# Expert-region pad rows: the dynamic pad stores between routing and the MoE tile loop, divided between two DMA-issuing engines

A Trainium2 kernel in raw Bass, reviewed for correctness before it was run.

## The reference

~~~python
import numpy as np
import jax
import jax.numpy as jnp
def _softmax(x, axis=-1):
    return jax.nn.softmax(x, axis=axis)
def _gelu(x):
    return jax.nn.gelu(x, approximate=True)
def _silu(x):
    return jax.nn.silu(x)
def _sigmoid(x):
    return jax.nn.sigmoid(x)
def _layernorm(x, axis=-1, eps=1e-05):
    m = jnp.mean(x, axis=axis, keepdims=True)
    v = jnp.var(x, axis=axis, keepdims=True)
    return (x - m) / jnp.sqrt(v + eps)
def _scatter_add(tgt, idx, src, axis=0):
    return tgt.at[idx].add(src)
def _segment_sum(src, seg, n):
    return jax.ops.segment_sum(src, seg, n)
kernel_name = 'mk_seq_preln_d1_jaxref_r8_34f60e'
def setup_inputs(seed: int=0):
    np.random.seed(seed)
    _w = jnp.asarray
    def _L0_attn_setup():
        import jax, jax.numpy as jnp
        import numpy as np
        EPS = 1e-05
        NUM_HEADS = 16
        FEATURE_DIM = 16
        CHUNK = 64
        def _phi(x):
            f = x.shape[-1]
            return (x[..., :, None] * x[..., None, :]).reshape(*x.shape[:-1], f * f)
        key = jax.random.key(seed)
        ks = jax.random.split(key, 5)
        b, l, d = (4, 256, 128)
        h, f = (NUM_HEADS, FEATURE_DIM)
        hd = d // h
        scale = 0.02
        return {'hidden_states': jax.random.normal(ks[0], (b, l, d), jnp.float32), 'Wq': jax.random.normal(ks[1], (d, h * f), jnp.float32) * scale, 'Wk': jax.random.normal(ks[2], (d, h * f), jnp.float32) * scale, 'Wv': jax.random.normal(ks[3], (d, h * hd), jnp.float32) * scale, 'Wo': jax.random.normal(ks[4], (h * hd, d), jnp.float32) * scale}
    _L0_attn_in = _L0_attn_setup()
    def _L0_ffn_setup():
        import jax, jax.numpy as jnp
        import numpy as np
        B, S, D, E, K = (4, 256, 128, 8, 2)
        H = 4 * D
        key = jax.random.key(seed)
        ks = jax.random.split(key, 4)
        sc = lambda n: 1.0 / np.sqrt(n)
        return {'x': jax.random.normal(ks[0], (B, S, D), jnp.float32), 'gate_w': jax.random.normal(ks[1], (D, E), jnp.float32) * sc(D), 'gate_b': jnp.zeros((E,), jnp.float32), 'w1': jax.random.normal(ks[2], (E, D, H), jnp.float32) * sc(D), 'b1': jnp.zeros((E, H), jnp.float32), 'w2': jax.random.normal(ks[3], (E, H, D), jnp.float32) * sc(H), 'b2': jnp.zeros((E, D), jnp.float32)}
    _L0_ffn_in = _L0_ffn_setup()
    _d = {'L0_attn_hidden_states': _L0_attn_in['hidden_states'], 'L0_attn_Wq': _L0_attn_in['Wq'], 'L0_attn_Wk': _L0_attn_in['Wk'], 'L0_attn_Wv': _L0_attn_in['Wv'], 'L0_attn_Wo': _L0_attn_in['Wo'], 'L0_ffn_gate_w': _L0_ffn_in['gate_w'], 'L0_ffn_gate_b': _L0_ffn_in['gate_b'], 'L0_ffn_w1': _L0_ffn_in['w1'], 'L0_ffn_b1': _L0_ffn_in['b1'], 'L0_ffn_w2': _L0_ffn_in['w2'], 'L0_ffn_b2': _L0_ffn_in['b2']}
    _x0 = _d['L0_attn_hidden_states']
    _d['L0_attn_hidden_states'] = jax.random.normal(jax.random.fold_in(jax.random.key(seed), 1), (16, 256, 128), dtype=_x0.dtype)
    del _x0
    return _d
def reference(L0_attn_hidden_states, L0_attn_Wq, L0_attn_Wk, L0_attn_Wv, L0_attn_Wo, L0_ffn_gate_w, L0_ffn_gate_b, L0_ffn_w1, L0_ffn_b1, L0_ffn_w2, L0_ffn_b2):
    def _L0_attn_ref(hidden_states, Wq, Wk, Wv, Wo):
        import jax, jax.numpy as jnp
        import numpy as np
        EPS = 1e-05
        NUM_HEADS = 16
        FEATURE_DIM = 16
        CHUNK = 64
        def _phi(x):
            f = x.shape[-1]
            return (x[..., :, None] * x[..., None, :]).reshape(*x.shape[:-1], f * f)
        b, l, d = hidden_states.shape
        h, f = (NUM_HEADS, FEATURE_DIM)
        hd = d // h
        q = (hidden_states @ Wq).reshape(b, l, h, f).transpose(0, 2, 1, 3)
        k = (hidden_states @ Wk).reshape(b, l, h, f).transpose(0, 2, 1, 3)
        v = (hidden_states @ Wv).reshape(b, l, h, hd).transpose(0, 2, 1, 3)
        q = q * f ** (-0.5)
        n = l // CHUNK
        qc = q.reshape(b, h, n, CHUNK, f)
        kc = k.reshape(b, h, n, CHUNK, f)
        vc = v.reshape(b, h, n, CHUNK, hd)
        phi_q = _phi(qc)
        phi_k = _phi(kc)
        mask = jnp.tril(jnp.ones((CHUNK, CHUNK), dtype=q.dtype))
        def step(carry, inp):
            S, z = carry
            pq, pk, qi, ki, vi = inp
            inter_o = jnp.einsum('bhcf,bhfd->bhcd', pq, S)
            inter_z = jnp.einsum('bhcf,bhf->bhc', pq, z)
            A = jnp.einsum('bhcf,bhsf->bhcs', qi, ki) ** 2 * mask
            intra_o = jnp.einsum('bhcs,bhsd->bhcd', A, vi)
            intra_z = A.sum(-1)
            o = (inter_o + intra_o) / (inter_z + intra_z + EPS)[..., None]
            S = S + jnp.einsum('bhcf,bhcd->bhfd', pk, vi)
            z = z + pk.sum(2)
            return ((S, z), o)
        f2 = f * f
        S0 = jnp.zeros((b, h, f2, hd), q.dtype)
        z0 = jnp.zeros((b, h, f2), q.dtype)
        xs = (jnp.moveaxis(phi_q, 2, 0), jnp.moveaxis(phi_k, 2, 0), jnp.moveaxis(qc, 2, 0), jnp.moveaxis(kc, 2, 0), jnp.moveaxis(vc, 2, 0))
        _, o = jax.lax.scan(step, (S0, z0), xs)
        o = jnp.moveaxis(o, 0, 2).reshape(b, h, l, hd)
        o = o.transpose(0, 2, 1, 3).reshape(b, l, h * hd)
        return o @ Wo
    def _L0_ffn_ref(x, gate_w, gate_b, w1, b1, w2, b2):
        import jax, jax.numpy as jnp
        import numpy as np
        B, S, D, E, K = (4, 256, 128, 8, 2)
        H = 4 * D
        Bx, Sx, Dx = x.shape
        n_exp = w1.shape[0]
        logits = jnp.einsum('bsd,de->bse', x, gate_w) + gate_b
        scores = jax.nn.softmax(logits, axis=-1)
        topk_s, topk_i = jax.lax.top_k(scores, K)
        onehot = jax.nn.one_hot(topk_i, n_exp, dtype=scores.dtype)
        dispatch = jnp.einsum('bske,bsk->bse', onehot, topk_s)
        xf = x.reshape(-1, Dx)
        wf = dispatch.reshape(-1, n_exp)
        out = jnp.zeros_like(xf)
        for i in range(n_exp):
            wi = wf[:, i:i + 1]
            h = jax.nn.relu(xf * wi @ w1[i] + b1[i])
            y = h @ w2[i] + b2[i]
            out = jnp.where(wi > 0, y, out)
        return out.reshape(Bx, Sx, Dx)
    x = L0_attn_hidden_states
    x = x + _L0_attn_ref(_layernorm(x, axis=-1), L0_attn_Wq, L0_attn_Wk, L0_attn_Wv, L0_attn_Wo)
    x = x + _L0_ffn_ref(_layernorm(x, axis=-1), L0_ffn_gate_w, L0_ffn_gate_b, L0_ffn_w1, L0_ffn_b1, L0_ffn_w2, L0_ffn_b2)
    return x
_drawn_inputs = setup_inputs
def setup_inputs(seed=0):
    import zlib
    import numpy as np
    out = dict(_drawn_inputs(seed))
    spreads = {'L0_ffn_gate_b': (0.0, 0.1), 'L0_ffn_b1': (0.0, 0.1), 'L0_ffn_b2': (0.0, 0.1)}
    factors = {}
    for name, (base, spread) in spreads.items():
        noise = np.random.default_rng([zlib.crc32(name.encode()), seed]).standard_normal(out[name].shape)
        drawn = base * np.exp(spread * noise) if base else spread * noise
        out[name] = jnp.asarray(drawn.astype(out[name].dtype))
    for name, factor in factors.items():
        out[name] = (out[name] * factor).astype(out[name].dtype)
    return out
~~~

## The kernel before

This version passed the check below.

Parts that the change does not touch are left out, as marked.

~~~python
import numpy as np
import concourse.bass as bass
from concourse import mybir
from contextlib import ExitStack
class Turn:
    def __init__(self, n, lap, slot):
        self.n, self.lap, self.slot = n, lap, slot
def turn(offset, ring, total, lap=None):
    if lap is None:
        return Turn(offset, offset // ring, offset % ring) if 0 <= offset < total else None
    return Turn(lap * ring + offset, lap + offset // ring, offset % ring)
def after(engine, semaphore, count):
    if not (isinstance(count, int) and count <= 0):
        engine.wait_ge(semaphore, count)
def wait_apart(engine, semaphore, count, met):
    if not isinstance(count, int):
        count = engine.to_reg(count)
    engine.wait_ge(*met)
    engine.wait_ge(semaphore, count)
def attention_moe_kernel(nc, x, Wq, Wk, Wv, Wo, gate_w, gate_b, w1, b1, w2, b2, out):
    fp32 = mybir.dt.float32
    bf16 = mybir.dt.bfloat16
    i32 = mybir.dt.int32
    ALU = mybir.AluOpType
    ACT = mybir.ActivationFunctionType
    AX = mybir.AxisListType
    NB, L, D = x.shape
    P = 128
    NTK = L // P
    H, F, HD = 16, 16, 8
    E, _, FF = w1.shape
    FC = FF // P
    TOK = NB * L
    LN_EPS = 1e-5
    ATT_EPS = 1e-5
    TINY = 1e-30
    Q_SCALE = float(F) ** -0.5
    HG = P // F
    NG = H // HG
    PARTS = 3
    K_SLOTS = (0, 0, 0, 1, 1, 2)
    Q_SLOTS = (0, 1, 2, 0, 1, 0)
    SLOTS = len(K_SLOTS)
    KS = SLOTS * F
    GROUPS = 4
    GH = H // GROUPS
    STRIP = 32
    SUB = 16
    REGION = TOK + P
    ROWW = 2 * D + 4
    IDCOL = 2 * D
    NOWHERE = TOK
    TILES = TOK // P + E - 1
    RING = 4
    region = nc.dram_tensor("expert_rows", (E * REGION + P, ROWW), fp32, kind="Internal").ap()
    scratch = nc.dram_tensor("qk_parts", (2, 2, PARTS, H, F, L), bf16, kind="Internal").ap()
    ctx = ExitStack()
    with ctx:
        def sb(name, shape, dt=fp32):
            return ctx.enter_context(nc.sbuf_tensor(name, shape, dt))
        def sem(name):
            return ctx.enter_context(nc.semaphore(name))
# ... lines 63 to 81 left out
        base = sb("base", [P, E])
        pad_rows = sb("pad_rows", [P, ROWW])
        tile_i = sb("tile_i", [1, TILES], i32)
        tile_no = sb("tile_no", [1, TILES])
# ... lines 86 to 103 left out
        row = [sb(f"row{i}", [P, NTK, ROWW]) for i in range(2)]
        stats2 = sb("stats2", [P, NTK, 6])
        mv2 = sb("mv2", [P, NTK, 2])
        ve2 = sb("ve2", [P, NTK])
        rstd2 = sb("rstd2", [P, NTK])
        x2n = [sb(f"x2n{i}", [P, NTK, D]) for i in range(2)]
        x2nT = sb("x2nT", [P, L])
        logit = sb("logit", [P, NTK, E])
        top = sb("top", [P, NTK])
        shifted = sb("shifted", [P, NTK, E])
        expo = sb("expo", [P, NTK, E])
        esum = sb("esum", [P, NTK])
        rsum = sb("rsum", [P, NTK])
        score = sb("score", [P, NTK, E])
        gap = sb("gap", [P, NTK, E, E])
        ahead = sb("ahead", [P, NTK, E, E])
        rank = sb("rank", [P, NTK, E])
        key0 = sb("key0", [P, NTK, E])
        key = sb("key", [P, NTK, E])
        chosen = sb("chosen", [P, NTK])
        onehot = sb("onehot", [P, NTK, E], bf16)
        picked = sb("picked", [P, NTK, E])
        weight = sb("weight", [P, NTK])
        place = sb("place", [P, NTK, E])
        placed = sb("placed", [P, NTK, E])
        nth = sb("nth", [P, NTK])
        slot_i = [sb(f"slot_i{i}", [P, NTK], i32) for i in range(2)]
        count = sb("count", [1, E])
        count_i = sb("count_i", [1, E], i32)
        ntile_f = sb("ntile_f", [1, E])
        ntile_i = sb("ntile_i", [1, E], i32)
        cum = [sb(f"cum{i}", [1, E]) for i in range(4)]
        passed = sb("passed", [1, TILES, E])
        tile_e = sb("tile_e", [1, TILES])
        passed_c = sb("passed_c", [1, TILES, E])
        first = sb("first", [1, TILES])
        local = sb("local", [1, TILES])
        e_row = sb("e_row", [1, TILES])
        t_row = sb("t_row", [1, TILES])
        row_i = sb("row_i", [1, TILES], i32)
        expert_i = sb("expert_i", [1, TILES], i32)
        xr = [sb(f"xr{i}", [P, ROWW]) for i in range(RING)]
        xwT = [sb(f"xwT{i}", [P, P]) for i in range(2)]
        hb = [sb(f"hb{i}", [P, FF]) for i in range(2)]
        hT = [sb(f"hT{i}", [P, FF]) for i in range(2)]
        x2b = [sb(f"x2b{i}", [P, D]) for i in range(2)]
        token_of = [sb(f"token_of{i}", [P, 1], i32) for i in range(RING)]
        y_sb = [sb(f"y_sb{i}", [P, D]) for i in range(RING)]
        bank = [ctx.enter_context(nc.psum_tensor(f"bank{i}", [P, 512], fp32)) for i in range(8)]
        score_bank = bank[0:3]
        av_bank = bank[3:5]
        prefix_bank = av_bank[1]
        p5, p6, p7 = bank[5], bank[6], bank[7]
        up_bank = bank[0:2]
        xw_bank = bank[2]
        hT_bank = bank[3:5]
        down_bank = bank[5:7]
        attn_w = sem("attn_w")
        moe_w = sem("moe_w")
        pads_in = sem("pads_in")
        pool_const = sem("pool_const")
        pool_step = sem("pool_step")
        dve_const = sem("dve_const")
        x_ln_in = [sem(f"x_ln_in{i}") for i in range(2)]
        x_res_in = [sem(f"x_res_in{i}") for i in range(2)]
        ln1_step = sem("ln1_step")
        ln1_stats = sem("ln1_stats")
        ln1_var = sem("ln1_var")
        ln1_rstd = sem("ln1_rstd")
        xn_ready = sem("xn_ready")
        tn_done = sem("tn_done")
        xnT_ready = sem("xnT_ready")
        proj_done = [sem("q_done"), sem("k_done")]
        high_ready = [sem("q_high"), sem("k_high")]
        rest_ready = [sem("q_rest"), sem("k_rest")]
        mid_ready = [sem("q_mid"), sem("k_mid")]
        low_ready = [sem("q_low"), sem("k_low")]
        parts_out = [sem(f"parts_out{i}") for i in range(2)]
        stack_in = [sem(f"stack_in{i}") for i in range(2)]
        v_done = sem("v_done")
        v_ready = sem("v_ready")
        scored = sem("scored")
        squared = sem("squared")
        masked = sem("masked")
        av_done = sem("av_done")
        u_ready = sem("u_ready")
        tu_done = sem("tu_done")
        den_step = sem("den_step")
        o_ready = sem("o_ready")
        to_done = sem("to_done")
        oT_ready = sem("oT_ready")
        wo_done = sem("wo_done")
        x2_ready = sem("x2_ready")
        ln2_step = sem("ln2_step")
        ln2_stats = sem("ln2_stats")
        ln2_var = sem("ln2_var")
        ln2_rstd = sem("ln2_rstd")
        x2n_ready = sem("x2n_ready")
        tx_done = sem("tx_done")
        x2nT_ready = sem("x2nT_ready")
        gate_done = sem("gate_done")
        logit_ready = sem("logit_ready")
        gap_ready = sem("gap_ready")
        top_ready = sem("top_ready")
        shifted_ready = sem("shifted_ready")
        expo_ready = sem("expo_ready")
        route_step = sem("route_step")
        onehot_ready = sem("onehot_ready")
        prefix_done = sem("prefix_done")
        prefix_read = sem("prefix_read")
        row_ready = sem("row_ready")
        rows_out = [sem(f"rows_out{i}") for i in range(2)]
        table_step = sem("table_step")
        counts_ready = sem("counts_ready")
        table_ready = sem("table_ready")
        xr_in = [sem(f"xr_in{i}") for i in range(RING)]
        xwt_done = sem("xwt_done")
        xwT_ready = sem("xwT_ready")
        up_done = sem("up_done")
        hb_ready = sem("hb_ready")
        ht_done = sem("ht_done")
        hT_ready = sem("hT_ready")
        down_done = sem("down_done")
        x2b_ready = sem("x2b_ready")
        y_ready = sem("y_ready")
        y_out = [sem(f"y_out{i}") for i in range(RING)]
        ROUTE_STEPS = 12
        consts = (pool_const, 2)
        ATTN_WEIGHTS = 6 * 16
        MOE_WEIGHTS = 4 * 16
        PERIODS = NB + 5
        LOOP_FROM, LOOP_LAPS = 5, (NB - 7) // 2
        def periods(engine, period):
            def item_at(p, lap=None):
                return lambda lag, total=NB: turn(p - lag, 2, total, lap)
            for p in range(-1, LOOP_FROM):
                period(item_at(p))
            with engine.Fori(0, LOOP_LAPS) as lap:
                for p in range(LOOP_FROM, LOOP_FROM + 2):
                    period(item_at(p, lap))
            for p in range(LOOP_FROM + 2 * LOOP_LAPS, PERIODS):
                period(item_at(p))
        def upto(count):
            return min(count, NB) if isinstance(count, int) else count
        def steps(engine, step):
            def item_at(s, lap=None):
                return lambda lag: turn(s - lag, RING, TILES, lap)
            laps = (TILES - 3 - RING) // RING
            for s in range(RING):
                step(item_at(s))
            with engine.Fori(0, laps) as lap:
                for s in range(RING, 2 * RING):
                    step(item_at(s, lap))
            for s in range(RING + RING * laps, TILES + 2):
                step(item_at(s))
        block = ctx.enter_context(nc.Block())
        @block.sync
        def _(sp):
            def load_stacks(b):
                after(sp, parts_out[b.slot], 32 * (b.lap + 1))
                after(sp, scored, 12 * (b.n - 1))
                for o, slots in ((0, Q_SLOTS), (1, K_SLOTS)):
                    for s, part in enumerate(slots):
                        sp.dma_start(stack[o][b.slot][F * s:F * (s + 1), :, :],
                                     scratch[b.slot, o, part].rearrange("h f t -> f h t")
                                     ).then_inc(stack_in[b.slot], 16)
            def load_x(b):
                after(sp, xn_ready, b.n - 1)
                sp.dma_start(x_ln[b.slot][:, :, :], x_tiles(b)).then_inc(x_ln_in[b.slot], 16)
            def load_residual(b):
                after(sp, x2_ready, b.n - 1)
                sp.dma_start(x_res[b.slot][:, :, :], x_tiles(b)).then_inc(x_res_in[b.slot], 16)
            def x_tiles(b):
                return x[bass.ds(b.n, 1)].rearrange("a (j p) d -> p (a j) d", p=P)
            def store_parts(b, o):
                wait_apart(sp, low_ready[o], b.n + 1, consts)
                if o == 0:
                    after(sp, stack_in[b.slot], 16 * 2 * SLOTS * b.lap)
                sp.dma_start(scratch[b.slot, o].rearrange("a (g h) f t -> (h f) a g t", g=NG),
                             parts[o][b.slot][:, :, :].rearrange("p a (g t) -> p a g t", g=NG)
                             ).then_inc(parts_out[b.slot], 16)
            for dst, src in ((wq_sb, Wq), (wk_sb, Wk), (wv_sb, Wv), (wo_sb, Wo), (gw_sb, gate_w)):
                if dst is wq_sb:
                    load_x(turn(0, 2, NB))
                sp.dma_start(dst[:, :], src).then_inc(attn_w, 16)
            sp.dma_start(gb_sb[:, :], gate_b.partition_broadcast(P)).then_inc(attn_w, 16)
            def period(at):
                if (b := at(1)):
                    load_stacks(b)
                if (b := at(-2)):
                    load_x(b)
                if (b := at(3)):
                    load_residual(b)
                if (b := at(0)):
                    store_parts(b, 0)
                    store_parts(b, 1)
            periods(sp, period)
            sp.wait_ge(counts_ready, 1)
            sp.wait_ge(pool_const, 1)
            for e in range(E):
                n = sp.value_load(count_i[0:1, e:e + 1], min_val=0, max_val=TOK)
                sp.dma_start(region[bass.ds(n + e * REGION, P), :], pad_rows[:, :]).then_inc(pads_in, 16)
            for i in range(2):
                sp.wait_ge(rows_out[i], 16 * NTK * (NB // 2))
            sp.wait_ge(pads_in, 16 * (E + 1))
            sp.wait_ge(table_ready, 1)
            def load_tile(t):
                after(sp, xwt_done, t.n - RING + 1)
                after(sp, x2b_ready, t.n - RING + 1)
                at_row = sp.value_load(row_i[0:1, bass.ds(t.n, 1)], min_val=0, max_val=E * REGION)
                sp.dma_start(xr[t.slot][:, :], region[bass.ds(at_row, P), :]).then_inc(xr_in[t.slot], 16)
            for s in range(RING):
                load_tile(turn(s, RING, TILES))
            with sp.Fori(0, TILES // RING - 1) as lap:
                for s in range(RING, 2 * RING):
                    load_tile(turn(s, RING, TILES, lap))
            for s in range(TILES // RING * RING, TILES):
                load_tile(turn(s, RING, TILES))
            for i in range(RING):
                sp.wait_ge(y_out[i], 16 * ((TILES - 1 - i) // RING + 1))
        @block.scalar
        def _(act):
            act.wait_ge(pool_const, 1)
            act.dma_start(region[E * REGION:E * REGION + P, :], pad_rows[:, :]).then_inc(pads_in, 16)
            def load_experts(p):
                if p == 1:
                    act.dma_start(w1_sb[:, :].rearrange("p (e n) -> p e n", e=E),
                                  w1.rearrange("e d n -> d e n")).then_inc(moe_w, 16)
                if p == 2:
                    act.dma_start(w2_sb[:, :].rearrange("p (e c n) -> p e c n", e=E, c=FC),
                                  w2.rearrange("e (c f) n -> f e c n", c=FC)).then_inc(moe_w, 16)
                if p == 3:
                    act.dma_start(b1_sb[:, :], b1.rearrange("e n -> (e n)").partition_broadcast(P)
                                  ).then_inc(moe_w, 16)
                if p == 4:
                    act.dma_start(b2_sb[:, :], b2.rearrange("e n -> (e n)").partition_broadcast(P)
                                  ).then_inc(moe_w, 16)
            def square(b, g):
                for k in range(3):
                    act.wait_ge(scored, 12 * b.n + 3 * g + k + 1)
                    if k == 0:
                        after(act, av_done, GROUPS * (b.n - 1) + g + 1)
                    nc.scalar.activation(scores[g][:, k, :, :].rearrange("p h t -> p (h t)"),
                                         score_bank[k][:, :], ACT.Square, scale=Q_SCALE).then_inc(squared, 1)
            def exponent(b):
                act.wait_ge(shifted_ready, b.n + 1)
                after(act, onehot_ready, b.n)
                nc.scalar.activation(expo[:, :, :], shifted[:, :, :], ACT.Exp).then_inc(expo_ready, 1)
            def copy_xnT(b):
                act.wait_ge(tn_done, b.n + 1)
                after(act, v_done, b.n - 1)
                nc.scalar.copy(xnT[b.slot][:, :], p6[:, 0:L]).then_inc(xnT_ready, 1)
            def high(b, o):
                act.wait_ge(proj_done[o], b.n + 1)
                after(act, parts_out[b.slot], 32 * b.lap)
                nc.scalar.copy(parts[o][b.slot][:, 0, :], (p6, p5)[o][:, :]).then_inc(high_ready[o], 1)
            def middle(b, o):
                act.wait_ge(rest_ready[o], b.n + 1)
                nc.scalar.copy(parts[o][b.slot][:, 1, :], rest[o][:, :]).then_inc(mid_ready[o], 1)
            def copy_u(b, g):
                act.wait_ge(av_done, GROUPS * b.n + 2 * g + 2)
                after(act, tu_done, b.n)
                nc.scalar.copy(u_sb[g][:, :], av_bank[g][:, 0:L]).then_inc(u_ready, 1)
            def copy_oT(b):
                act.wait_ge(to_done, b.n + 1)
                after(act, wo_done, b.n)
                nc.scalar.copy(oT[:, :], p7[:, 0:L]).then_inc(oT_ready, 1)
            def copy_x2nT(b):
                act.wait_ge(tx_done, b.n + 1)
                after(act, gate_done, b.n)
                nc.scalar.copy(x2nT[:, :], p6[:, 0:L]).then_inc(x2nT_ready, 1)
            def period(at):
                new, core, late, tail, route, nxt = at(0), at(2), at(3), at(4), at(5), at(-1)
                if core:
                    square(core, 0)
                if new:
                    high(new, 0)
                if route:
                    exponent(route)
                if core:
                    square(core, 1)
                if late:
                    copy_u(late, 1)
                if new:
                    middle(new, 0)
                    high(new, 1)
                if core:
                    square(core, 2)
                if new:
                    middle(new, 1)
                if tail:
                    copy_x2nT(tail)
                if core:
                    square(core, 3)
                if nxt:
                    copy_xnT(nxt)
                if late:
                    copy_oT(late)
                if core:
                    copy_u(core, 0)
                if new and isinstance(new.n, int):
                    load_experts(new.n)
            periods(act, period)
            def step(at):
                if (t := at(-1)):
                    copy_xwT(t)
                if (t := at(1)):
                    act.wait_ge(ht_done, t.n + 1)
                    after(act, down_done, t.n - 1)
                    nc.scalar.activation(hT[t.slot % 2][:, :], hT_bank[t.slot % 2][:, :],
                                         ACT.Relu).then_inc(hT_ready, 1)
            def copy_xwT(t):
                act.wait_ge(xwt_done, t.n + 1)
                after(act, up_done, t.n - 1)
                nc.scalar.copy(xwT[t.slot % 2][:, :], xw_bank[:, 0:P]).then_inc(xwT_ready, 1)
            copy_xwT(turn(0, RING, TILES))
            steps(act, step)
        @block.gpsimd
        def _(pool):
            nc.gpsimd.memset(pad_rows[:, :], 0.0).then_inc(pool_step, 1)
            nc.gpsimd.memset(ident[:, :], 0.0)
            nc.gpsimd.memset(before[:, :], 1.0)
            nc.gpsimd.memset(ones[:, :], 1.0)
            nc.gpsimd.memset(minus_half[:, :], -0.5)
            nc.gpsimd.memset(ties[:, :, :], -TINY)
            nc.gpsimd.memset(base[:, :], -float(REGION)).then_inc(pool_step, 1)
            pool.wait_ge(pool_step, 2)
            nc.gpsimd.memset(pad_rows[:, IDCOL:IDCOL + 1].bitcast(i32), NOWHERE).then_inc(pool_const, 1)
            nc.gpsimd.affine_select(out=ident[:, :], in_=ident[:, :], compare_op=ALU.not_equal, fill=1.0,
                                    base=0, pattern=[[-1, P]], channel_multiplier=1)
            nc.gpsimd.affine_select(out=before[:, :], in_=before[:, :], compare_op=ALU.is_gt, fill=0.0,
                                    base=0, pattern=[[1, P]], channel_multiplier=-1)
            nc.gpsimd.affine_select(out=ties[:, :, :], in_=ties[:, :, :], compare_op=ALU.is_gt, fill=TINY,
                                    base=0, pattern=[[1, E], [-1, E]], channel_multiplier=0)
            nc.gpsimd.iota(number1_i[:, :], pattern=[[1, E]], base=1, channel_multiplier=0)
            nc.gpsimd.iota(tile_i[:, :], pattern=[[1, TILES]], base=0, channel_multiplier=0)
            nc.gpsimd.iota(token_i[:, :], pattern=[[P, NTK]], base=0, channel_multiplier=1).then_inc(pool_step, 1)
            pool.wait_ge(pool_step, 3)
            nc.gpsimd.tensor_copy(number1[:, :], number1_i[:, :])
            nc.gpsimd.tensor_copy(tile_no[:, :], tile_i[:, :])
            nc.gpsimd.tensor_copy(token[:, :], token_i[:, :]).then_inc(pool_const, 1)
            def mask(b, g):
                for k, of in ((0, 1), (2, 3)):
                    wait_apart(pool, squared, 12 * b.n + 3 * g + of, consts)
                    nc.gpsimd.affine_select(out=scores[g][:, k, :, :], in_=scores[g][:, k, :, :],
                                            compare_op=ALU.is_ge, fill=0.0, base=0,
                                            pattern=[[0, GH], [1, P]], channel_multiplier=-1).then_inc(masked, 1)
            def reciprocal_root(b, mv, ve, rstd, stats, var, done):
                wait_apart(pool, stats, b.n + 1, consts)
                nc.gpsimd.tensor_scalar_add(ve[:, :], mv[:, :, 1], LN_EPS).then_inc(var, 1)
                pool.wait_ge(var, b.n + 1)
                nc.gpsimd.tensor_tensor(rstd[:, :], ve[:, :], minus_half[:, :], ALU.pow).then_inc(done, 1)
            def compare(b):
                pool.wait_ge(logit_ready, b.n + 1)
                after(pool, onehot_ready, b.n)
                for j in range(NTK):
                    last = nc.gpsimd.tensor_tensor(gap[:, j, :, :], logit[:, j, :].unsqueeze(1).broadcast_to([P, E, E]),
                                                   logit[:, j, :].unsqueeze(2).broadcast_to([P, E, E]), ALU.subtract)
                last.then_inc(gap_ready, 1)
            def scatter(b):
                wait_apart(pool, row_ready, b.n + 1, consts)
                for j in range(NTK):
                    nc.gpsimd.indirect_dma_start(
                        out=region, out_offset=bass.IndirectOffsetOnAxis(ap=slot_i[b.slot][:, j:j + 1], axis=0),
                        in_=row[b.slot][:, j, :], in_offset=None).then_inc(rows_out[b.slot], 16)
            def norm1(b):
                reciprocal_root(b, mv1, ve1, rstd1, ln1_stats, ln1_var, ln1_rstd)
            def period(at):
                core, tail, route, nxt = at(2), at(4), at(5), at(-1)
                if core:
                    mask(core, 0)
                if route:
                    compare(route)
                if tail:
                    reciprocal_root(tail, mv2, ve2, rstd2, ln2_stats, ln2_var, ln2_rstd)
                if nxt:
                    norm1(nxt)
                if core:
                    mask(core, 1)
                    mask(core, 2)
                if route:
                    scatter(route)
                if core:
                    mask(core, 3)
            periods(pool, period)
            pool.wait_ge(moe_w, MOE_WEIGHTS)
            pool.wait_ge(table_ready, 1)
            def add_bias(t):
                e = pool.value_load(expert_i[0:1, bass.ds(t.n, 1)], min_val=0, max_val=E - 1)
                pool.wait_ge(xr_in[t.slot], 16 * (t.lap + 1))
                after(pool, y_ready, t.n - 1)
                nc.gpsimd.tensor_tensor(x2b[t.slot % 2][:, :], xr[t.slot][:, D:2 * D],
                                        b2_sb[:, bass.ds(e * D, D)], ALU.add)
                if not isinstance(t.lap, int) or t.lap:
                    wait_apart(pool, y_out[t.slot], 16 * t.lap, consts)
                nc.gpsimd.tensor_copy(token_of[t.slot][:, :],
                                      xr[t.slot][:, IDCOL:IDCOL + 1].bitcast(i32)).then_inc(x2b_ready, 1)
            def scatter_out(t):
                wait_apart(pool, y_ready, t.n + 1, consts)
                nc.gpsimd.indirect_dma_start(
                    out=out.rearrange("b l d -> (b l) d"),
                    out_offset=bass.IndirectOffsetOnAxis(ap=token_of[t.slot][:, 0:1], axis=0),
                    in_=y_sb[t.slot][:, :], in_offset=None,
                    bounds_check=TOK - 1, oob_is_err=False).then_inc(y_out[t.slot], 16)
            def step(at):
                if (t := at(0)):
                    add_bias(t)
                if (t := at(2)):
                    scatter_out(t)
            steps(pool, step)
        @block.vector
        def _(dve):
            for i in range(2):
                nc.vector.memset(v_ext[i][:, :, :, :, :], 0.0)
                nc.vector.memset(row[i][:, :, :], 0.0).then_inc(dve_const, 1)
            dve.wait_ge(dve_const, 2)
            for i in range(2):
                for r in range(2):
                    nc.vector.memset(v_ext[i][:, :, r, :, SUB * r + HD:SUB * r + HD + 1], 1.0)
            dve.wait_ge(pool_const, 2)
            def norm_stats(b, src, stats, mv, step, done):
                for j in range(NTK):
                    ins = nc.vector.bn_stats(stats[:, j, :], src[:, j, :])
                ins.then_inc(step, 1)
                wait_apart(dve, step, b.n + 1, consts)
                for j in range(NTK):
                    ins = nc.vector.bn_aggr(mv[:, j, :], stats[:, j, :])
                ins.then_inc(done, 1)
            def norm1_stats(b):
                dve.wait_ge(x_ln_in[b.slot], 16 * (b.lap + 1))
                norm_stats(b, x_ln[b.slot], stats1, mv1, ln1_step, ln1_stats)
            def norm1_apply(b):
                dve.wait_ge(ln1_rstd, b.n + 1)
                after(dve, tn_done, b.n)
                for j in range(NTK):
                    ins = nc.vector.tensor_scalar(xn[:, j, :], x_ln[b.slot][:, j, :], mv1[:, j, 0:1],
                                                  rstd1[:, j:j + 1], ALU.subtract, ALU.mult)
                ins.then_inc(xn_ready, 1)
            def split(b, o):
                dve.wait_ge(high_ready[o], b.n + 1)
                nc.vector.tensor_tensor(rest[o][:, :], (p6, p5)[o][:, :], parts[o][b.slot][:, 0, :],
                                        ALU.subtract).then_inc(rest_ready[o], 1)
            def low(b, o):
                dve.wait_ge(mid_ready[o], b.n + 1)
                nc.vector.tensor_tensor(parts[o][b.slot][:, 2, :], rest[o][:, :], parts[o][b.slot][:, 1, :],
                                        ALU.subtract).then_inc(low_ready[o], 1)
            def place_v(b):
                dve.wait_ge(v_done, b.n + 1)
                after(dve, av_done, GROUPS * (b.n - 1))
                for r in range(2):
                    ins = nc.vector.tensor_copy(
                        v_ext[b.slot][:, :, r, :, SUB * r:SUB * r + HD],
                        p5[:, 0:NTK * H * HD].rearrange("p (j x r d) -> p j x r d", j=NTK, r=2, d=HD)[:, :, :, r, :])
                ins.then_inc(v_ready, 1)
            def divide(b):
                dve.wait_ge(tu_done, b.n + 1)
                heads = p5[:, :].rearrange("p (j h w) -> p j h w", h=HG, w=SUB)
                nc.vector.tensor_scalar_add(den[:, :, :], heads[:, :, :, HD], ATT_EPS).then_inc(den_step, 1)
                dve.wait_ge(den_step, 2 * b.n + 1)
                nc.vector.reciprocal(rden[:, :, :], den[:, :, :]).then_inc(den_step, 1)
                dve.wait_ge(den_step, 2 * b.n + 2)
                after(dve, to_done, b.n)
                nc.vector.tensor_tensor(o_sb[:, :, :, :].rearrange("p j g (h d) -> p (j g) h d", d=HD),
                                        heads[:, :, :, 0:HD],
                                        rden[:, :, :].unsqueeze(3).broadcast_to([P, NG * NTK, HG, HD]),
                                        ALU.mult).then_inc(o_ready, 1)
            def residual(b):
                dve.wait_ge(wo_done, b.n + 1)
                dve.wait_ge(x_res_in[b.slot], 16 * (b.lap + 1))
                after(dve, rows_out[b.slot], 16 * NTK * b.lap)
                nc.vector.tensor_tensor(row[b.slot][:, :, D:2 * D],
# ... lines 575 to 619 left out
            def route_place(b):
# ... lines 621 to 629 left out
                stepped(b, 11, nc.vector.reduce_sum(nth[:, :], placed[:, :, :], AX.X))
                nc.vector.scalar_tensor_tensor(out=slot_i[b.slot][:, :], in0=chosen[:, :], scalar=float(REGION),
                                               in1=nth[:, :], op0=ALU.mult, op1=ALU.add)
            def route_row(b):
# ... lines 634 to 673 left out
            dve.wait_ge(prefix_read, NB)
            tabled(nc.vector.tensor_scalar_add(count[:, :], base[0:1, :], float(REGION)))
            nc.vector.tensor_copy(count_i[:, :], count[:, :]).then_inc(counts_ready, 1)
            tabled(nc.vector.tensor_scalar(ntile_f[:, :], count[:, :], 1.0 / P,
                                            (P - 1) / P - 0.5 + 0.5 / P, ALU.mult, ALU.add))
# ... lines 679 to 691 left out
            nc.vector.tensor_tensor(local[:, :], tile_no[:, :], first[:, :], ALU.subtract)
            tabled(nc.vector.tensor_scalar(e_row[:, :], tile_e[:, :], float(REGION), None, ALU.mult))
            tabled(nc.vector.scalar_tensor_tensor(out=t_row[:, :], in0=local[:, :], scalar=float(P),
                                                   in1=e_row[:, :], op0=ALU.mult, op1=ALU.add))
            nc.vector.tensor_scalar(row_i[:, :], t_row[:, :], float(E * REGION), None, ALU.min)
            nc.vector.tensor_scalar(expert_i[:, :], tile_e[:, :], float(E - 1), None,
                                    ALU.min).then_inc(table_ready, 1)
            dve.wait_ge(table_ready, 1)
            dve.wait_ge(moe_w, MOE_WEIGHTS)
            def step(at):
                if (t := at(0)):
                    dve.wait_ge(up_done, t.n + 1)
                    after(dve, ht_done, t.n - 1)
                    e = dve.value_load(expert_i[0:1, bass.ds(t.n, 1)], min_val=0, max_val=E - 1)
                    nc.vector.tensor_tensor(hb[t.slot % 2][:, :], up_bank[t.slot % 2][:, :],
                                            b1_sb[:, bass.ds(e * FF, FF)], ALU.add).then_inc(hb_ready, 1)
                if (t := at(2)):
                    dve.wait_ge(down_done, t.n + 1)
# ... lines 710 to 715 left out
        def _(pe):
# ... lines 717 to 800 left out
            def prefix(b):
# ... lines 802 to 807 left out
                mm(prefix_bank[:, 2 * E:3 * E], ones[:, :], onehot[:, 1, :], start=False).then_inc(prefix_done, 1)
            pe.wait_ge(pool_const, 2)
            pe.wait_ge(attn_w, ATTN_WEIGHTS)
            def period(at):
# ... lines 812 to 854 left out
            def go_up(t):
                e = pe.value_load(expert_i[0:1, bass.ds(t.n, 1)], min_val=0, max_val=E - 1)
                pe.wait_ge(xwT_ready, t.n + 1)
                after(pe, hb_ready, t.n - 1)
                mm(up_bank[t.slot % 2][:, :], xwT[t.slot % 2][:, :],
                   w1_sb[:, bass.ds(e * FF, FF)]).then_inc(up_done, 1)
            def transpose_h(t):
                pe.wait_ge(hb_ready, t.n + 1)
# ... lines 863 to 866 left out
            def go_down(t):
                e = pe.value_load(expert_i[0:1, bass.ds(t.n, 1)], min_val=0, max_val=E - 1)
                pe.wait_ge(hT_ready, t.n + 1)
                after(pe, y_ready, t.n - 1)
                for c in range(FC):
                    last = mm(down_bank[t.slot % 2][:, 0:D], hT[t.slot % 2][:, c * P:(c + 1) * P],
                              w2_sb[:, bass.ds(e * (FC * D) + c * D, D)], start=c == 0, stop=c == FC - 1)
                last.then_inc(down_done, 1)
            def step(at):
# ... lines 876 to 885 left out
_INS = ['L0_attn_hidden_states', 'L0_attn_Wq', 'L0_attn_Wk', 'L0_attn_Wv', 'L0_attn_Wo', 'L0_ffn_gate_w',
        'L0_ffn_gate_b', 'L0_ffn_w1', 'L0_ffn_b1', 'L0_ffn_w2', 'L0_ffn_b2']
def kernel(**inputs):
# ... lines 889 to 894 left out
    for name in _INS:
        a = _np.ascontiguousarray(inputs[name])
        arrays[f"in_{name}"] = a
        args.append(nc.dram_tensor(f"in_{name}", a.shape, _mybir.dt.from_np(a.dtype), kind="ExternalInput").ap())
    shape = inputs[_INS[0]].shape
    args.append(nc.dram_tensor("out_0", shape, _mybir.dt.float32, kind="ExternalOutput").ap())
# ... lines 901 to 904 left out
~~~

## The change

After routing, each expert's block of `region` must be closed with 128 pad rows placed right behind its last real token. This version issues those eight stores from two engines. A shared helper `pad_experts(engine, half)` lets SP write the even experts and ACT the odd ones. The aim is to shorten the serial chain of register load and DMA issue before the first `load_tile`, while `pads_in` still collects all completions for one wait on SP.

~~~diff
--- before.py
+++ after.py
@@ -255,8 +255,14 @@
                 for s in range(RING, 2 * RING):
                     step(item_at(s, lap))
             for s in range(RING + RING * laps, TILES + 2):
                 step(item_at(s))
+        def pad_experts(engine, half):
+            engine.wait_ge(counts_ready, 1)
+            engine.wait_ge(pool_const, 1)
+            for e in range(half, E, 2):
+                n = engine.value_load(count_i[0:1, e:e + 1], min_val=0, max_val=TOK)
+                engine.dma_start(region[bass.ds(n + e * REGION, P), :], pad_rows[:, :]).then_inc(pads_in, 16)
         block = ctx.enter_context(nc.Block())
         @block.sync
         def _(sp):
             def load_stacks(b):
@@ -297,13 +303,9 @@
                 if (b := at(0)):
                     store_parts(b, 0)
                     store_parts(b, 1)
             periods(sp, period)
-            sp.wait_ge(counts_ready, 1)
-            sp.wait_ge(pool_const, 1)
-            for e in range(E):
-                n = sp.value_load(count_i[0:1, e:e + 1], min_val=0, max_val=TOK)
-                sp.dma_start(region[bass.ds(n + e * REGION, P), :], pad_rows[:, :]).then_inc(pads_in, 16)
+            pad_experts(sp, 0)
             for i in range(2):
                 sp.wait_ge(rows_out[i], 16 * NTK * (NB // 2))
             sp.wait_ge(pads_in, 16 * (E + 1))
             sp.wait_ge(table_ready, 1)
@@ -415,8 +417,9 @@
             def copy_xwT(t):
                 act.wait_ge(xwt_done, t.n + 1)
                 after(act, up_done, t.n - 1)
                 nc.scalar.copy(xwT[t.slot % 2][:, :], xw_bank[:, 0:P]).then_inc(xwT_ready, 1)
+            pad_experts(act, 1)
             copy_xwT(turn(0, RING, TILES))
             steps(act, step)
         @block.gpsimd
         def _(pool):
~~~

## The check

The check is the build for the chip, then a run in the instruction-level simulator with its race detector on. The run must end, and the outputs must be finite and agree with the reference within bounds. The ways it can end:

A. it passes
B. a data race: two accesses to the same memory (SBUF, PSUM or DRAM) that nothing orders, a PSUM bank conflict among them
C. a semaphore race: a wait that different increments can meet, or an increment or clear that is not ordered with a wait and can change what the wait sees
D. deadlock or hang: instructions wait on each other for ever, whether the build finds the cycle, the simulator stops, or the run times out
E. NaN or inf turns up in an output or on the way
F. wrong values: finite, but they differ from the reference by more than the check allows
G. a read of memory that was never written or still holds another tile's data, or an access out of bounds
H. the build refuses the kernel: no space, an operand or instruction that the hardware rules do not allow, or a check of the builder such as low-precision accumulation
I. the chip stops the program with an error

## The review, before the run

The numbers used are NB=16, L=256, TOK=4096, P=128, E=8, REGION=4224 and TILES=39.

**`pads_in` count.** ACT's early store of the block at `E * REGION` adds 16. `range(0, 8, 2)` on SP gives four stores and 64. `range(1, 8, 2)` on ACT gives four stores and 64. The sum is 144, and SP waits for `16 * (E + 1)` = 144. It is the only wait on this semaphore and asks for the full total, so no partial mix of completions can pass it. The semaphore already took increments from ACT and SP before the change, and those were not ordered with each other either.

**Deadlock.** SP now needs ACT's stores before the first `load_tile`. ACT issues them before `copy_xwT(turn(0, RING, TILES))`. That order is essential: `copy_xwT` waits for `xwt_done`, which needs `xr_in`, which needs SP to be past `pads_in`. ACT's new wait is `counts_ready`, raised by DVE after `dve.wait_ge(prefix_read, NB)`. Everything leading there is period work, and ACT has already issued all of its period work, including every `exponent`. DVE's table code waits on nothing from ACT's tile loop. No cycle is closed.

**`count_i`.** DVE writes it once, with `.then_inc(counts_ready, 1)` on that same instruction. ACT reads it after its own `engine.wait_ge(counts_ready, 1)`. Only one increment of `counts_ready` is visible, and nothing shown writes `count_i` again. Two engines waiting on it is harmless.

**`pad_rows`.** The pool writes zeros, waits on `pool_step`, then writes NOWHERE with `.then_inc(pool_const, 1)`. Both engines wait for `pool_const` >= 1. ACT had already passed that wait at its start. Afterwards there are only reads.

**`region`, pads against pads.** Expert e covers rows e*4224+n to e*4224+n+127 with n <= 4096, so the last row is at most e*4224+4223. Blocks of neighbouring experts cannot meet, so SP and ACT stores in flight together touch separate bytes. The early block starts at row 33792, just past expert 7's last possible row.

**`region`, pads against scatters.** The last pool scatters may still be in flight, since `rows_out` is waited for after the pads. Scatters land on ranks 0 to n-1 of each expert and pads start at n, so the rows are disjoint. This overlap existed when SP issued all eight stores, and that version passed. Moving four to ACT changes no address.

**`region`, readers.** Every tile load is on SP behind both `rows_out` waits (256 each), `pads_in` >= 144 and `table_ready`. ACT's stores are covered through `pads_in`. Each expert still gets its pad, odd and even, so no tile reads an unwritten row.

**Build.** `value_load` is used on SP, pool, DVE and PE, but this is its first use on ACT in the code shown. It is also ACT's first DMA with a register address. The DMA page of the Trainium skill treats transfers issued from SP and ACT alike as HWDGE, and this is a plain fp32 copy with no cast or accumulate. The destination shape is the one SP used. Four more loaded values are modest beside the value loads that pool and PE carry. The helper is defined before the Block, after every tensor and semaphore it names.

**Other state.** PSUM banks, `xr`, `x2b`, `y_sb` and the table arithmetic are unchanged. ACT's activations only start the tile loop somewhat later, and each remains held by its own semaphores. Numerics are identical, since the same bytes go to the same rows.

**Least trusted place.** It is ACT's stores at register-held offsets. They are a new kind of instruction for that engine's stream, and they run beside the scatters with only address disjointness keeping them apart.

Chances: A 93%, B 2%, C 1.5%, D 1%, E 0.3%, F 0.5%, G 0.4%, H 1%, I 0.3%.

Forecast: A

## The result

The version passed the check.

## Which parts matter

Each of these was run through the same check:

- the change without its part at lines 301 to 305 (from `sp.wait_ge(counts_ready, 1)`) of the kernel before: failed with a data race ("RaceCondition: Single-core race (core 0) / WRITE(expert_rows) without proper synchronization with prior op WRITE(expert_rows) that updates pads_in to 48, but this WRITE only waited on pads_in >= 0. Both are SDMA packets (numbered per (queue, engine) ring, over the whole run, in the order their producers registered them): prior is packets on HWDGE queue of Activation (qActDynamicHW) engines 0,1,2,3,4,5,6,7,8,9,10,11,12,13,14,15 (#5 on engine 0); current is packets on HWDGE queue of SP (qSPDynamicHW) engines 0,1,2,3,4,5,6,7,8,9,10,11,12,13,14,15 (#263 on e")
- the change without its part at lines 419 to 419 (from `copy_xwT(turn(0, RING, TILES))`) of the kernel before: deadlocked ("DeadlockException: Deadlock detected! / simulate(): machine quiescent with 9 timeline(s) still parked — deadlock: /   core 0 I-1296: parked on SemWait { wait: SyncWait { sync_type: semaphore, id: 172, ant_name: Some("xwt_done"), wait_mode: sem_ge_imm, wait_value: Some(1), wait_reg: None }, receive_overhead_ns: 8 }")

## Why

The split holds for three main reasons, beside the source waits and the readers' waits below: the two halves together write each expert's pad once, the completion count still adds up, and ACT's share comes before its first tile-loop wait. The two part-removed runs test the first two directly.

**Each pad row has one writer.** `for e in range(half, E, 2)` with halves 0 and 1 gives SP experts 0, 2, 4, 6 and ACT experts 1, 3, 5, 7. Nothing orders the two engines' stores against each other. They need no order, because each store covers rows e*4224+n to e*4224+n+127. With n <= 4096, the last row is at most e*4224+4223, below the next expert's first row.

One run kept SP's old loop over `range(E)` beside ACT's new call. The odd experts then had two writers, and the run failed with a data race. The prior write was on ACT's queue, the current one on SP's, and "this WRITE only waited on pads_in >= 0". That run differs from the passing version only in SP's extra odd stores, so disjoint rows are what make the unordered stores legal. Giving both calls the same half would bring the double writing back and leave four experts without pads (not run).

**The count.** ACT's early block adds 16, SP's four stores add 64 and ACT's four add 64. The total is 144, which is what `sp.wait_ge(pads_in, 16 * (E + 1))` asks for. Because the wait asks for the whole total, it does not matter in which order the engines' increments arrive. With SP's eight stores kept as well, the total would be 208, and 144 would no longer mean that every pad had landed.

**ACT's place in its stream.** The other run left out `pad_experts(act, 1)`. In code order, SP issues its four pad stores, waits for `rows_out`, then for `pads_in`, and only then reaches its first `load_tile`. ACT goes from its periods straight to `copy_xwT(turn(0, RING, TILES))`, which waits for `xwt_done` >= 1.

`pads_in` can reach only 16 + 64 = 80, so SP never loads a tile. The first tile transpose needs that load, so ACT waits as well. The simulator reports nine parked timelines, one of them on `xwt_done` with wait value 1. ACT's `copy_xwT` for tile 0 waits for exactly that value, and SP's only wait of that value lies beyond the `pads_in` wait.

Putting the call after `copy_xwT` would close a real cycle: ACT would wait for a tile that SP loads only after ACT's pads. That placement was not run.

**Sources of the stores.** `count_i` is written by the DVE instruction that carries `.then_inc(counts_ready, 1)`. `pad_rows` is finished by the pool instruction that carries the first `pool_const`. The helper waits for both on whichever engine runs it. Dropping either wait on ACT was not run.

**Readers.** Every `load_tile` is on SP behind both `rows_out` waits, `pads_in` and `table_ready`, so ACT's stores reach the readers through the shared count.

**Not settled.** No run isolates pads against scatters still in flight. Their separation rests on ranks 0 to n-1 against rows from n, and on both full versions passing. Whether the split shortens anything is not shown either. The PE lines that raise `xwt_done` are left out, so that link is read from names and from the deadlock run.

## On a chip

The DMA page of the Trainium skill says that DMAs issued from SP and ACT run on the same 16 DMA engines and interleave, so splitting the issue saves only sequencer time; the gain on a chip is open. It also says that only the full semaphore increment shows that data has landed, which the wait for all 144 respects. No chip run is shown.

## The review in hindsight

The forecast of a pass was right. Two steps decided it, and the runs bear both out. The first was the sum 16 + 64 + 64 = 144 against SP's only wait on `pads_in`. The second was the row arithmetic showing that "Blocks of neighbouring experts cannot meet". The data race in the run with SP's old loop kept shows that the disjoint rows carry the argument, since there the same unordered stores overlapped.

The review also said of ACT's stores that "ACT issues them before `copy_xwT(turn(0, RING, TILES))`. That order is essential", and gave the chain from `xwt_done` back to `pads_in`. The deadlock run left a timeline parked on `xwt_done` >= 1, at the end of that chain. It left the call out and did not move it, so the order itself was not tested.

Its least trusted place, ACT's stores at register-held offsets beside the scatters, raised no complaint. No real flaw stands out.

## What to carry to other kernels

When a loop of DMA stores is divided between two engines, check that the index sets cover every item exactly once: an item written by both, with nothing that orders the two writes, is a write-write race, even with identical bytes. Re-add the completion count against the final wait, since a missing share leaves that wait unmet for ever and an extra one can let it pass before every store has landed. Then check that the new engine issues its share before any wait that depends, through other engines, on the collecting wait.
